# Moving part of the x1 transposes off TensorE: VectorE 32×32 block transposes plus SBUF-to-SBUF DMAs in the packed slots

A Trainium2 kernel in raw Bass, reviewed for correctness before it was run.

## The reference

~~~python
import numpy as np
import jax
import jax.numpy as jnp
def _softmax(x, axis=-1):
    return jax.nn.softmax(x, axis=axis)
def _gelu(x):
    return jax.nn.gelu(x, approximate=True)
def _silu(x):
    return jax.nn.silu(x)
def _sigmoid(x):
    return jax.nn.sigmoid(x)
def _layernorm(x, axis=-1, eps=1e-05):
    m = jnp.mean(x, axis=axis, keepdims=True)
    v = jnp.var(x, axis=axis, keepdims=True)
    return (x - m) / jnp.sqrt(v + eps)
def _scatter_add(tgt, idx, src, axis=0):
    return tgt.at[idx].add(src)
def _segment_sum(src, seg, n):
    return jax.ops.segment_sum(src, seg, n)
kernel_name = 'mk_seq_postln_d1_jaxref_r4_234f24'
def setup_inputs(seed: int=0):
    np.random.seed(seed)
    _w = jnp.asarray
    def _L0_attn_setup():
        import jax, jax.numpy as jnp
        import numpy as np
        D_MODEL = 256
        NUM_HEADS = 4
        KEY_DIM = 256
        VALUE_DIM = 512
        HEAD_QK = KEY_DIM // NUM_HEADS
        HEAD_V = VALUE_DIM // NUM_HEADS
        EPS = 1e-05
        CHUNK = 64
        ROPE_BASE = 10000.0
        def apply_rotary(q, k):
            n, d = (q.shape[1], q.shape[-1])
            inv_freq = 1.0 / ROPE_BASE ** (jnp.arange(0, d, 2, dtype=jnp.float32) / d)
            t = jnp.arange(n, dtype=jnp.float32)
            freqs = jnp.outer(t, inv_freq)
            cos = jnp.cos(freqs)[None, :, None, :]
            sin = jnp.sin(freqs)[None, :, None, :]
            def rot(x):
                x1, x2 = jnp.split(x, 2, axis=-1)
                return jnp.concatenate([x1 * cos - x2 * sin, x2 * cos + x1 * sin], axis=-1)
            return (rot(q), rot(k))
        def chunk_retention(q, k, v, gamma, chunk=CHUNK):
            B, H, N, dk = q.shape
            dv = v.shape[-1]
            NC = N // chunk
            qc = jnp.moveaxis(q.reshape(B, H, NC, chunk, dk), 2, 0)
            kc = jnp.moveaxis(k.reshape(B, H, NC, chunk, dk), 2, 0)
            vc = jnp.moveaxis(v.reshape(B, H, NC, chunk, dv), 2, 0)
            idx = jnp.arange(chunk)
            rel = idx[:, None] - idx[None, :]
            D = jnp.where(rel >= 0, gamma[:, None, None] ** rel, 0.0)
            cross_q = (gamma[:, None] ** (idx + 1))[None, :, :, None]
            cross_k = (gamma[:, None] ** (chunk - 1 - idx))[None, :, :, None]
            gC = (gamma ** chunk)[None, :, None, None]
            def step(S, qkv):
                qb, kb, vb = qkv
                attn = jnp.einsum('bhid,bhjd->bhij', qb, kb) * D[None]
                o_intra = jnp.einsum('bhij,bhjd->bhid', attn, vb)
                o_inter = jnp.einsum('bhid,bhde->bhie', qb * cross_q, S)
                S_new = gC * S + jnp.einsum('bhjd,bhje->bhde', kb * cross_k, vb)
                return (S_new, o_intra + o_inter)
            S0 = jnp.zeros((B, H, dk, dv), dtype=q.dtype)
            _, o = jax.lax.scan(step, S0, (qc, kc, vc))
            return jnp.moveaxis(o, 0, 2).reshape(B, H, N, dv)
        def rmsnorm(x, w):
            var = jnp.mean(x * x, axis=-1, keepdims=True)
            return x * jax.lax.rsqrt(var + EPS) * w
        key = jax.random.key(seed)
        ks = jax.random.split(key, 7)
        B, N = (2, 1024)
        s = 0.02
        return {'x': jax.random.normal(ks[0], (B, N, D_MODEL), dtype=jnp.float32), 'Wq': jax.random.normal(ks[1], (D_MODEL, D_MODEL), dtype=jnp.float32) * s, 'Wk': jax.random.normal(ks[2], (D_MODEL, D_MODEL), dtype=jnp.float32) * s, 'Wv': jax.random.normal(ks[3], (D_MODEL, VALUE_DIM), dtype=jnp.float32) * s, 'Wg': jax.random.normal(ks[4], (D_MODEL, VALUE_DIM), dtype=jnp.float32) * s, 'Wo': jax.random.normal(ks[5], (VALUE_DIM, D_MODEL), dtype=jnp.float32) * s, 'gn_weight': jnp.ones((HEAD_V,), dtype=jnp.float32)}
    _L0_attn_in = _L0_attn_setup()
    def _L0_ffn_setup():
        import jax, jax.numpy as jnp
        import numpy as np
        DIM = 256
        HIDDEN = 768
        SCALE = 1.0 / 127.0
        def _dequant(w_int, dtype):
            return w_int.astype(dtype) * jnp.asarray(SCALE, dtype)
        key = jax.random.key(seed)
        k_x, k_g, k_u, k_d = jax.random.split(key, 4)
        x = jax.random.normal(k_x, (4, 512, DIM), dtype=jnp.float32)
        w_gate = jax.random.randint(k_g, (HIDDEN, DIM), -127, 128, dtype=jnp.int32)
        w_up = jax.random.randint(k_u, (HIDDEN, DIM), -127, 128, dtype=jnp.int32)
        w_down = jax.random.randint(k_d, (DIM, HIDDEN), -127, 128, dtype=jnp.int32)
        return {'x': x, 'w_gate': w_gate, 'w_up': w_up, 'w_down': w_down}
    _L0_ffn_in = _L0_ffn_setup()
    _d = {'L0_attn_x': _L0_attn_in['x'], 'L0_attn_Wq': _L0_attn_in['Wq'], 'L0_attn_Wk': _L0_attn_in['Wk'], 'L0_attn_Wv': _L0_attn_in['Wv'], 'L0_attn_Wg': _L0_attn_in['Wg'], 'L0_attn_Wo': _L0_attn_in['Wo'], 'L0_attn_gn_weight': _L0_attn_in['gn_weight'], 'L0_ffn_w_gate': _L0_ffn_in['w_gate'], 'L0_ffn_w_up': _L0_ffn_in['w_up'], 'L0_ffn_w_down': _L0_ffn_in['w_down']}
    _x0 = _d['L0_attn_x']
    _d['L0_attn_x'] = jax.random.normal(jax.random.fold_in(jax.random.key(seed), 1), (8, 512, 256), dtype=_x0.dtype)
    del _x0
    return _d
def reference(L0_attn_x, L0_attn_Wq, L0_attn_Wk, L0_attn_Wv, L0_attn_Wg, L0_attn_Wo, L0_attn_gn_weight, L0_ffn_w_gate, L0_ffn_w_up, L0_ffn_w_down):
    def _L0_attn_ref(x, Wq, Wk, Wv, Wg, Wo, gn_weight):
        import jax, jax.numpy as jnp
        import numpy as np
        D_MODEL = 256
        NUM_HEADS = 4
        KEY_DIM = 256
        VALUE_DIM = 512
        HEAD_QK = KEY_DIM // NUM_HEADS
        HEAD_V = VALUE_DIM // NUM_HEADS
        EPS = 1e-05
        CHUNK = 64
        ROPE_BASE = 10000.0
        def apply_rotary(q, k):
            n, d = (q.shape[1], q.shape[-1])
            inv_freq = 1.0 / ROPE_BASE ** (jnp.arange(0, d, 2, dtype=jnp.float32) / d)
            t = jnp.arange(n, dtype=jnp.float32)
            freqs = jnp.outer(t, inv_freq)
            cos = jnp.cos(freqs)[None, :, None, :]
            sin = jnp.sin(freqs)[None, :, None, :]
            def rot(x):
                x1, x2 = jnp.split(x, 2, axis=-1)
                return jnp.concatenate([x1 * cos - x2 * sin, x2 * cos + x1 * sin], axis=-1)
            return (rot(q), rot(k))
        def chunk_retention(q, k, v, gamma, chunk=CHUNK):
            B, H, N, dk = q.shape
            dv = v.shape[-1]
            NC = N // chunk
            qc = jnp.moveaxis(q.reshape(B, H, NC, chunk, dk), 2, 0)
            kc = jnp.moveaxis(k.reshape(B, H, NC, chunk, dk), 2, 0)
            vc = jnp.moveaxis(v.reshape(B, H, NC, chunk, dv), 2, 0)
            idx = jnp.arange(chunk)
            rel = idx[:, None] - idx[None, :]
            D = jnp.where(rel >= 0, gamma[:, None, None] ** rel, 0.0)
            cross_q = (gamma[:, None] ** (idx + 1))[None, :, :, None]
            cross_k = (gamma[:, None] ** (chunk - 1 - idx))[None, :, :, None]
            gC = (gamma ** chunk)[None, :, None, None]
            def step(S, qkv):
                qb, kb, vb = qkv
                attn = jnp.einsum('bhid,bhjd->bhij', qb, kb) * D[None]
                o_intra = jnp.einsum('bhij,bhjd->bhid', attn, vb)
                o_inter = jnp.einsum('bhid,bhde->bhie', qb * cross_q, S)
                S_new = gC * S + jnp.einsum('bhjd,bhje->bhde', kb * cross_k, vb)
                return (S_new, o_intra + o_inter)
            S0 = jnp.zeros((B, H, dk, dv), dtype=q.dtype)
            _, o = jax.lax.scan(step, S0, (qc, kc, vc))
            return jnp.moveaxis(o, 0, 2).reshape(B, H, N, dv)
        def rmsnorm(x, w):
            var = jnp.mean(x * x, axis=-1, keepdims=True)
            return x * jax.lax.rsqrt(var + EPS) * w
        B, N, _ = x.shape
        H = NUM_HEADS
        q1 = (x @ Wq).reshape(B, N, H, HEAD_QK)
        k1 = (x @ Wk).reshape(B, N, H, HEAD_QK)
        q1, k1 = apply_rotary(q1, k1)
        q = jnp.transpose(q1, (0, 2, 1, 3)) * HEAD_QK ** (-0.5)
        k = jnp.transpose(k1, (0, 2, 1, 3))
        v = jnp.transpose((x @ Wv).reshape(B, N, H, HEAD_V), (0, 2, 1, 3))
        gamma = 1.0 - jnp.exp2(-5.0 - jnp.arange(H, dtype=jnp.float32))
        o = chunk_retention(q, k, v, gamma)
        o = jnp.transpose(o, (0, 2, 1, 3))
        o = rmsnorm(o, gn_weight)
        g = jax.nn.silu(x @ Wg)
        o = o.reshape(B, N, VALUE_DIM) * g
        return o @ Wo
    def _L0_ffn_ref(x, w_gate, w_up, w_down):
        import jax, jax.numpy as jnp
        import numpy as np
        DIM = 256
        HIDDEN = 768
        SCALE = 1.0 / 127.0
        def _dequant(w_int, dtype):
            return w_int.astype(dtype) * jnp.asarray(SCALE, dtype)
        wg = _dequant(w_gate, x.dtype)
        wu = _dequant(w_up, x.dtype)
        wd = _dequant(w_down, x.dtype)
        gate = jnp.einsum('bsd,hd->bsh', x, wg)
        up = jnp.einsum('bsd,hd->bsh', x, wu)
        h = jax.nn.silu(gate) * up
        return jnp.einsum('bsh,dh->bsd', h, wd)
    x = L0_attn_x
    x = _layernorm(x + _L0_attn_ref(x, L0_attn_Wq, L0_attn_Wk, L0_attn_Wv, L0_attn_Wg, L0_attn_Wo, L0_attn_gn_weight), axis=-1)
    x = _layernorm(x + _L0_ffn_ref(x, L0_ffn_w_gate, L0_ffn_w_up, L0_ffn_w_down), axis=-1)
    return x
_drawn_inputs = setup_inputs
def setup_inputs(seed=0):
    import zlib
    import numpy as np
    out = dict(_drawn_inputs(seed))
    spreads = {'L0_attn_gn_weight': (1.0, 0.6)}
    factors = {}
    for name, (base, spread) in spreads.items():
        noise = np.random.default_rng([zlib.crc32(name.encode()), seed]).standard_normal(out[name].shape)
        drawn = base * np.exp(spread * noise) if base else spread * noise
        out[name] = jnp.asarray(drawn.astype(out[name].dtype))
    for name, factor in factors.items():
        out[name] = (out[name] * factor).astype(out[name].dtype)
    return out
~~~

## The kernel before

This version passed the check below.

Parts that the change does not touch are left out, as marked.

~~~python
from contextlib import ExitStack
import numpy as np
import concourse.bass as bass
from concourse import mybir
F32 = mybir.dt.float32
F32R = mybir.dt.float32r
I32 = mybir.dt.int32
ALU = mybir.AluOpType
ACT = mybir.ActivationFunctionType
P = 128
D = 256
KD = D // P
H = 4
DK = 64
DV = 128
V = H * DV
CHUNK = 64
HID = 768
HB = HID // P
SEQ = 512
TS = SEQ // P
EPS = 1e-5
ROPE_BASE = 10000.0
SCALE = float(np.float32(1.0 / 127.0))
X1T_LAG, DOWN_LAG = 3, 6
WARM_UP = 8
FFN_LAG = 4
NATURAL = 2 * TS
FFN_PARTS = 6
PACKED = NATURAL + 1
CHUNKED = PACKED - 1
def rope_tables():
    f32 = np.float32
    inv_freq = (f32(1.0) / np.power(f32(ROPE_BASE), np.arange(0, DK, 2, dtype=f32) / f32(DK))).astype(f32)
    angle = np.outer(np.arange(SEQ, dtype=f32), inv_freq).astype(f32)
    cos, sin = np.cos(angle).astype(np.float64), np.sin(angle).astype(np.float64)
    gamma = 1.0 - np.exp2(-5.0 - np.arange(H))
    steps = np.arange(SEQ) - SEQ // 2
    decay = np.stack([gamma ** steps[:, None] * DK ** -0.5, gamma ** -steps[:, None]], 1)
    full = decay[:, None, :, :, None] * np.stack([cos, sin], 1)[:, :, None, None]
    full = full.reshape(TS, P, 2, 2 * H, DK // 2).transpose(1, 0, 2, 3, 4)
    turned = (decay[:, 0, :, None, None] * np.stack([cos, sin], 1)[:, None]).reshape(2, 256, 2, 2, 2, DK // 2)
    by_row = np.empty((P, 2, 2, 2, 256))
    for a in range(2):
        for e in range(2):
            rows = slice(a * DK + e * (DK // 2), a * DK + (e + 1) * (DK // 2))
            part = turned[:, :, :, a].transpose(4, 0, 2, 3, 1)
            by_row[rows, :, :, 0] = part[:, :, :, 0]
# ... lines 49 to 51 left out
def build_block(nc, xT, x, w_proj, w_o, gn, w_ffn, rope, rope_by_row, out):
    tokens = x.shape[0]
    NT = tokens // P
    NSEQ = NT // TS
    LAST = NT + DOWN_LAG + 2
    with ExitStack() as ctx:
        def sb(name, shape, dt=F32):
            return ctx.enter_context(nc.sbuf_tensor(name, shape, dt))
        def bank(name):
            return ctx.enter_context(nc.psum_tensor(name, [P, 512], F32))
        def sem(name):
            return ctx.enter_context(nc.semaphore(name))
        NF = KD * 2 * HID + HB * D
        NFP = FFN_PARTS
        LINE = 16
# ... lines 67 to 120 left out
        ve1 = sb("ve1", [P, 1])
        rs1 = sb("rs1", [P, 1])
        st2 = sb("st2", [P, 2, 6])
        mv2 = sb("mv2", [P, 2, 2])
        ve2 = sb("ve2", [P, 2, 1])
        rs2 = sb("rs2", [P, 2, 1])
        wp_raw = wf_int[:, 0:3 * KD * 512].bitcast(F32).rearrange("p (c k n) -> p c k n", c=3, k=KD)
        z2 = wo_raw[:, 0:2, :]
        state = states[:, 0]
        act_g, h_full, x2, x1_late = (
            wf_int[:, c * 512:(c + n) * 512].bitcast(F32).rearrange("p (r n) -> p r n", r=rings)
            for c, n, rings in ((0, 1, 2), (1, 1, 2), (2, 1, 2), (3, 2, 4)))
        def ffn_part(c):
            return slice(c * NF // NFP, (c + 1) * NF // NFP)
        def ffn_kept(c):
            shift = 3 * LINE if c * NF // NFP >= KD * 2 * HID else 0
            return slice(c * NF // NFP + shift, (c + 1) * NF // NFP + shift)
        def gate_up(w, k, kind, hb):
            at = (k * 2 + kind) * HID + hb * P
            return w[:, at:at + P]
        def down_w(w, hb):
            at = KD * 2 * HID + 3 * LINE + hb * D
            return w[:, at:at + D]
        b_rows = [bank("b_rows0"), bank("b_rows1")]
        b_turn = bank("b_turn")
# ... lines 146 to 155 left out
        ones_filled, consts, chunk_filled = sem("ones_filled"), sem("consts"), sem("chunk_filled")
        wp_high, wp_split = sem("wp_high"), sem("wp_split")
        wo_scaled, wo_high, wo_split = sem("wo_scaled"), sem("wo_high"), sem("wo_split")
        filled, wf_high, wf_split = sem("filled"), sem("wf_high"), sem("wf_split")
        low_squared, wide_summed, wide_known = sem("low_squared"), sem("wide_summed"), sem("wide_known")
        xT_high, xT_first, xT_split = sem("xT_high"), sem("xT_first"), sem("xT_split")
        qk_done, v_done, g_done = sem("qk_done"), sem("v_done"), sem("g_done")
        rot_parts, rotated = sem("rot_parts"), sem("rotated")
        k_parts, q_cosines = sem("k_parts"), sem("q_cosines")
        q_parts, q_rotated = sem("q_parts"), sem("q_rotated")
        q_first_done, q_first_copied, q_first_turned = sem("q_first_done"), sem("q_first_copied"), sem("q_first_turned")
        qkT_done, qkT_kept = sem("qkT_done"), sem("qkT_kept")
        v_copied, g_gated = sem("v_copied"), sem("g_gated")
        scores_done, masked = sem("scores_done"), sem("masked")
        o_done, state_done = sem("o_done"), sem("state_done")
        state_half, state_kept = sem("state_half"), sem("state_kept")
        update_done, mid_kept, next_kept, recalled = sem("update_done"), sem("mid_kept"), sem("next_kept"), sem("recalled")
        squared, ms_ready, rms_ready, y_ready = sem("squared"), sem("ms_ready"), sem("rms_ready"), sem("y_ready")
        yT_done, yT_high, yT_split = sem("yT_done"), sem("yT_high"), sem("yT_split")
        wo_done, z1_ready, z1_stats, z1_moments = sem("wo_done"), sem("z1_ready"), sem("z1_stats"), sem("z1_moments")
        z1_var, z1_rstd, x1_ready = sem("z1_var"), sem("z1_rstd"), sem("x1_ready")
        x1T_done, x1T_high, x1T_split = sem("x1T_done"), sem("x1T_high"), sem("x1T_split")
        ffn_done = [sem(f"ffn_done{j}") for j in range(3)]
        silu_done = [sem(f"silu_done{j}") for j in range(3)]
        h_ready = [sem(f"h_ready{j}") for j in range(3)]
# ... lines 181 to 187 left out
        def half(h):
            return slice((h % 2) * DK, (h % 2 + 1) * DK)
        def at(n, lag):
            s = n + lag
            return s, s // TS, s % TS
        def chunked(n):
            return CHUNKED <= n < NT - 1
        def turned(ap):
            return ap.rearrange("p (b n) -> p b n", b=2)[:, ::-1]
        def head_bank(n, a):
            return b_ffn[a] if is_slot(n, 1) else b_head[a]
        def update_bank(s, t, j):
            return b_state[:, 0:2 * DV] if j == 0 else x1_bank(s, t)[:, 256:256 + 2 * DV]
        def scores_of(n, h):
            w = CHUNK if chunked(n) else P
# ... lines 203 to 209 left out
        def update_of(n, a):
            return b_state[:, 0:256] if a == 0 else x1_bank(*at(n, 1)[::2])[:, 256:512]
        def nexts_to(n):
            return 3 * ((n - CHUNKED) // TS) + min(n % TS + 1, TS - 1)
        def x1_of(n):
            return x1[:, n % 4, :] if n // 4 % 2 == 0 else x1_late[:, n % 4, :]
        def ffn_at(b, j):
            return LAST_FFN_BANKS.get((b, j), (3 * b + j) % 2)
        def ffn_before(b, j):
            if (b, j) in LAST_FFN_BANKS:
                same = [x for x, place in LAST_FFN_BANKS.items() if place == ffn_at(b, j)]
                i = same.index((b, j))
                if i > 0:
                    return same[i - 1]
                return (NT - 2, 1) if ffn_at(b, j) == (3 * (NT - 2) + 1) % 2 else (NT - 2, 2)
            return (b, 0) if j == 2 else (b - 1, j + 1)
        def packed_rows(s, k):
            return b_rows[(5 * s + k) % 2]
        def exists(n, lo=0):
            return not isinstance(n, int) or lo <= n < NT
        def is_slot(s, n):
            return isinstance(s, int) and s == n
        def ffn_slot(s):
            return not isinstance(s, int) or FFN_LAG <= s < NT + FFN_LAG
        def states_to(q, t):
            return 3 * q + min(t + 1, TS - 1)
        def halves_to(n, q, t):
            return states_to(q, t) - (0 if is_slot(n, 0) else 1)
        def row_bank(t, k):
# ... lines 239 to 270 left out
        def down_bank(s, t):
# ... lines 272 to 274 left out
            return packed_rows(n + 7, 0) if n + 7 >= PACKED else row_bank(t + 1, 1)
        def x1_bank(s, t):
            return b_head[0] if isinstance(s, int) and s >= NT else b_ffn[(3 * t) % 2]
        def back(q, t, lag):
            d = t - lag
            return q + d // TS, d % TS
        LAST_ROWS = {
# ... lines 282 to 284 left out
        LAST_FFN_BANKS = {
# ... lines 286 to 290 left out
        def _(sp):
            def load_xT(pair, ring):
                sp.dma_start(xT_raw[:, ring], xT[bass.ds(pair * P, P), :].rearrange("p (k n) -> p k n", k=KD)).then_inc(xT_in[ring], 16)
            def load_x(pair, ring):
                rows = x[bass.ds(pair * 2 * P, 2 * P), :].rearrange("(a p) d -> p a d", p=P)
                sp.dma_start(x_sb[:, 2 * ring:2 * ring + 2, :], rows).then_inc(x_in[ring], 16)
            def load_w_proj(c):
                for k in range(KD):
                    sp.dma_start(wp_raw[:, c, k], w_proj[c, k]).then_inc(wp_in[KD * c + k], 16)
            load_xT(0, 0)
            load_w_proj(0)
            load_w_proj(1)
            load_w_proj(2)
            sp.dma_start(rope_sb[:, 0], rope[0]).then_inc(rope_in[0], 16)
            sp.dma_start(rope_sb[:, 1], rope[1]).then_inc(rope_in[1], 16)
            load_xT(1, 1)
            sp.dma_start(wo_raw[:], w_o).then_inc(wo_in, 16)
            sp.dma_start(gn_sb[:], gn).then_inc(gn_in, 16)
            load_x(0, 0)
            sp.wait_ge(wp_split, 3 * KD)
            for c in range(NFP):
                if c == 1:
                    sp.wait_ge(xT_split, 2)
                    load_xT(2, 0)
                if c == 2:
                    sp.dma_start(rope_sb[:, 2], rope[2]).then_inc(rope_in[2], 16)
                sp.dma_start(wf_int[:, ffn_part(c)], w_ffn[c]).then_inc(wf_in[c], 16)
            sp.dma_start(rope_sb[:, 3], rope[3]).then_inc(rope_in[3], 16)
            load_x(1, 1)
            for r in range(2):
                sp.dma_start(rope_q[:, r], rope_by_row[r]).then_inc(rope_q_in[r], 16)
            def slot(s, q, t):
                ring = t // 2
                pair = 2 * q + t // 2 + 2
                if natural(s) and t % 2 == 1 and not is_slot(s, 1):
                    sp.wait_ge(xT_split, s + 1)
                    load_xT(pair, ring)
                if not natural(s) and t % 2 == 0 and (not isinstance(s, int) or 2 * pair < NT):
                    sp.wait_ge(xT_split, s + 2)
                    load_xT(pair, ring)
                m = s - 3
                if t % 2 == 0 and exists(m) and (not isinstance(s, int) or m + 4 < NT):
                    qm, tm = back(q, t, 3)
                    sp.wait_ge(z1_ready, m + 1)
                    load_x(2 * qm + tm // 2 + 2, tm // 2)
                n = s - DOWN_LAG - 2
                if exists(n):
                    tn = back(q, t, DOWN_LAG + 2)[1]
                    sp.wait_ge(x2_ready, n + 1)
                    if is_slot(n, NT - 1):
                        sp.dma_start(out[n * P:(n + 1) * P, 0:P], x2_of(n, tn % 2)[:, 0:P]).then_inc(stored[tn % 2], 16)
                    else:
                        sp.dma_start(out[bass.ds(n * P, P), :], x2_of(n, tn % 2)).then_inc(stored[tn % 2], 16)
            def drain():
                for s in range(NT, LAST):
                    slot(s, s // TS, s % TS)
                for r in range(2):
                    sp.wait_ge(stored[r], 16 * (NT // 2))
                sp.wait_ge(last_stored, 16)
            for s in range(NT):
                slot(s, s // TS, s % TS)
            drain()
        @block.tensor
        def _(pe):
            def wait_bank(s, k, stages):
                n, banks = len(stages), 2 if len(stages) == len(row_stages) else 1
                for d in range(banks, 6 * n, banks):
                    back_slots, stage = divmod(k - d, n)
                    lag, read = stages[stage]
                    m = s + back_slots - lag
                    if exists(m):
                        pe.wait_ge(read, m + 1)
                        return
            row_stages = [(0, v_copied), (DOWN_LAG + 1, z2_ready), (0, rot_parts), (0, g_gated), (2, z1_ready)]
# ... lines 365 to 482 left out
            def free_heads(s, q, t):
# ... lines 484 to 494 left out
                if tn > 0:
                    pe.wait_ge(state_kept, states_to(qn, tn - 1))
                elif exists(n - 2):
                    pe.wait_ge(state_kept, states_to(qn, tn) - 1)
                if tn < TS - 1:
                    pe.wait_ge(v_copied, n + 1)
                    if ffn_slot(s - 1):
                        pe.wait_ge(h_ready[1], s - FFN_LAG)
                    elif is_slot(s, 3):
                        pe.wait_ge(y_ready, 2)
            def recall_and_score(s, q, t):
# ... lines 506 to 514 left out
                        for h in range(H):
                            for i in range(2):
                                pe.matmul(o_of(n, h)[half(i)], q_of(n, tn, h)[:, half(i)], state[half(h), h // 2],
                                          start=h < 2, stop=False, skip_group_check=True)
                    for h in range(H):
                        for j in range(2):
                            mm = pe.matmul(scores_of(n, h)[half(j)], qkT[half(h), 2 + h // 2, half(j)],
                                           q_of(n, tn, h), start=(tn == 0 and h < 2), stop=True,
                                           skip_group_check=True)
                    mm.then_inc(scores_done, 1)
            def turn_x1(s, q, t):
                n, tn = s - X1T_LAG, back(q, t, X1T_LAG)[1]
                if exists(n):
                    pe.wait_ge(x1_ready, n + 1)
                    if isinstance(s, int) and s >= NT:
                        pe.wait_ge(y_ready, NT - 1)
                        pe.wait_ge(masked, NT)
                        pe.wait_ge(x1T_split, n)
                    elif ffn_slot(s - 1):
                        pe.wait_ge(h_ready[1], s - FFN_LAG)
                        if s >= PACKED and t > 0:
                            pe.wait_ge(next_kept, nexts_to(s - 1))
                    else:
                        pe.wait_ge(y_ready, 2)
                    dst = x1_bank(s, t)
                    for k in range(KD):
                        mm = pe.transpose(dst[:, k * P:(k + 1) * P], x1_of(n)[:, k * P:(k + 1) * P], ident[:])
                    mm.then_inc(x1T_done, 1)
            def retain(s, q, t):
                n, (qn, tn) = s - 1, back(q, t, 1)
# ... lines 545 to 587 left out
            def heads_ready(s):
# ... lines 589 to 593 left out
                if m >= CHUNKED:
                    pe.wait_ge(y_ready, m)
                    pe.wait_ge(mid_kept, m - CHUNKED + 1)
                else:
                    pe.wait_ge(state_kept, states_to(m // TS, m % TS))
# ... lines 599 to 640 left out
            def last_recalls():
                n = NT - 1
                def recall_beside_scores(a):
# ... lines 644 to 652 left out
                    return mm
                pe.wait_ge(next_kept, nexts_to(n - 1))
                recall_beside_scores(0).then_inc(recalled, 1)
                recall(n - 1)
# ... lines 657 to 666 left out
                mm.then_inc(o_done, 1)
            def gate_up_block(s, q, t, j, wide, last_waits=None):
                if not ffn_slot(s):
                    return
                f, ring = s - FFN_LAG, ((t - FFN_LAG) // 2) % 2
                hb, dst = 3 * (t % 2) + j, b_ffn[ffn_at(s, j)]
                if j == 0 or s >= NT - 1:
                    behind = 2 if s < NT - 1 or t % 2 == 0 or s == NT - 1 and dst is x1_bank(s, t) else 3
                    pe.wait_ge(x1T_split, s - behind)
                if s < PACKED:
                    if j == 0 and t > 0:
                        pe.wait_ge(state_half, halves_to(s - 1, q, t - 1))
                bb, jb = ffn_before(s, j)
                if ffn_slot(bb):
                    pe.wait_ge(h_ready[jb], bb - FFN_LAG + 1)
                mov = [(x1T_hi[:, ring, k, :], x1T_lo[:, ring, k, :]) for k in range(KD)]
                for kind in range(2):
                    stat = [(gate_up(wf_hi, k, kind, hb), gate_up(wf_lo, k, kind, hb) if wide else None)
                            for k in range(KD)]
                    mm = split_product(dst[:, kind * 256:(kind + 1) * 256], stat, mov,
                                       last_waits=last_waits if kind == 1 else None)
                mm.then_inc(ffn_done[j], 1)
            def attention_out(s, q, t, free=None, last_waits=None):
                n = s - 2
                if exists(n):
# ... lines 692 to 694 left out
                    if without_down(s):
                        pe.wait_ge(rot_parts, s + 1)
                    elif free:
                        pe.wait_ge(*free)
                    elif n + 3 > PACKED:
                        pe.wait_ge(z2_ready, n - 3)
                    else:
# ... lines 702 to 722 left out
            def sum_wide():
                pe.wait_ge(low_squared, NFP)
                pe.wait_ge(x1T_split, 1)
                pe.matmul(b_ffn[1][:, 0:NFP], ones[:], wide_rows[:], start=True, stop=True).then_inc(wide_summed, 1)
            def warm(n):
# ... lines 728 to 861 left out
        def _(act):
            def split_xT(s, q, t):
                ring, at = t // 2, (t % 2) * P
                act.wait_ge(xT_in[ring], 16 * (q + 1))
                if exists(s - 4):
                    act.wait_ge(g_done, s - 3)
                act.copy(xT_hi[:, ring, :, at:at + P], xT_raw[:, ring, :, at:at + P]).then_inc(xT_high, 1)
            def keep_qk(s, q, t):
                n = s - 1
                if exists(n):
# ... lines 872 to 874 left out
                    first = 0 if natural(n) else 2
                    act.copy(qkT[:, first:4], b_turn[:, first * P:512].rearrange("p (b n) -> p b n", n=P)).then_inc(
                        qkT_kept, 1)
            def turn_quarters(dst, src, a):
                low, high = slice(a * DK, a * DK + DK // 2), slice(a * DK + DK // 2, (a + 1) * DK)
                act.copy(dst[low], src[high, 0:256])
                return act.copy(dst[high], src[low, 0:256])
            def turn_q(s, q, t, a):
                if exists(s) and has_q(s, t):
# ... lines 884 to 890 left out
            def copy_first_q():
                act.wait_ge(q_first_done, 1)
                act.copy(q_first[:], b_turn[:, 0:256]).then_inc(q_first_copied, 1)
            def turn_first_q():
                act.wait_ge(q_first_copied, 1)
                turn_quarters(q_first_turn, q_first, 0)
                turn_quarters(q_first_turn, q_first, 1).then_inc(q_first_turned, 1)
            def copy_v(s, q, t):
                if exists(s):
                    act.wait_ge(v_done, s + 1)
                    if exists(s - 2):
                        act.wait_ge(o_done, s - 1)
                        if s < PACKED:
                            act.wait_ge(state_done, states_to(*back(q, t, 2)))
                    act.copy(v_sb[:, t % 2], v_bank(s, t)[:]).then_inc(v_copied, 1)
            def split_x1T(s, q, t):
                n = s - X1T_LAG
                if exists(n):
                    ring, at = ((t - 3) // 2) % 2, ((t - 3) % 2) * P
                    act.wait_ge(x1T_done, n + 1)
                    if exists(n - 4):
                        act.wait_ge(ffn_done[2], n - 2 if (t - 3) % 2 == 0 else n - 3)
                    act.copy(x1T_hi[:, ring, :, at:at + P],
                             x1_bank(s, t)[:, 0:KD * P].rearrange("p (k n) -> p k n", k=KD)).then_inc(x1T_high, 1)
            def gate_v(s, q, t):
                if exists(s):
                    act.wait_ge(g_done, s + 1)
                    if exists(s - 4):
                        act.wait_ge(y_ready, s - 3)
                    if not chunked(s):
                        act.activation(g_sb[:, t], g_bank(s, t)[:], ACT.Silu).then_inc(g_gated, 1)
                        return
                    by_head = lambda ap: ap.rearrange("p (c a n) -> p a c n", a=2, n=DV)
                    src, dst = by_head(g_bank(s, t)[:]), by_head(g_sb[:, t])
                    act.activation(dst[:, 0], src[:, 0], ACT.Silu)
                    for a in range(2):
                        last = act.activation(dst[half(1 - a), 1], src[half(a), 1], ACT.Silu)
                    last.then_inc(g_gated, 1)
            def split_y(s, q, t):
                n = s - 2
                if exists(n):
                    act.wait_ge(yT_done, n + 1)
                    if exists(n - 1):
                        act.wait_ge(wo_done, n)
                    act.copy(yT_hi[:], b_turn[:]).then_inc(yT_high, 1)
            def mean_squares(s, q, t):
                n, tn = s - 1, back(q, t, 1)[1]
# ... lines 938 to 955 left out
            def split_h(s, t, j):
# ... lines 957 to 960 left out
                if exists(f - 4):
                    act.wait_ge(down_done, f - 2 if t % 2 == 0 else f - 3)
                act.copy(h_hi[:, ((t - FFN_LAG) // 2) % 2, hb], h_full[:, u]).then_inc(h_high[j], 1)
            def split_ffn(c):
                act.wait_ge(wf_in[c], 16)
                act.copy(wf_hi[:, ffn_kept(c)], wf_int[:, ffn_part(c)]).then_inc(wf_high, 1)
            def sum_low_ffn(c):
                act.wait_ge(wf_split, c + 1)
# ... lines 969 to 972 left out
            def split_w_proj(c, k):
                act.wait_ge(wp_in[KD * c + k], 16)
                act.copy(wp_hi[:, c, k], wp_raw[:, c, k]).then_inc(wp_high, 1)
            split_xT(0, 0, 0)
            split_w_proj(0, 0)
# ... lines 978 to 982 left out
            def steady_slot(s, q, t):
# ... lines 984 to 994 left out
                turn_q(s, q, t, 0)
                split_x1T(s, q, t)
                split_y(s, q, t)
                turn_q(s, q, t, 1)
                split_h(s - 1, t - 1, 2)
                gate_v(s, q, t)
                gate(s, t, 0)
                turn_first_q()
            def packed_slot(s):
                q, t = s // TS, s % TS
                b, tb = s - 1, (s - 1) % TS
                if s == PACKED:
                    mean_squares(*at(s - 2, 1))
                else:
                    split_x1T(*at(s - 4, X1T_LAG))
                    gate_v(*at(s, -1))
                if exists(s + 3):
                    split_xT(*at(s, 3))
                keep_qk(s, q, t)
                if s > PACKED:
                    gate(b, tb, 0)
                gate(b, tb, 1)
                if s > PACKED:
                    split_y(*at(s - 3, 2))
                split_h(b, tb, 0)
                split_h(b, tb, 1)
                gate(b, tb, 2)
                turn_q(s, q, t, 0)
                turn_q(s, q, t, 1)
                split_h(b, tb, 2)
                if s > PACKED:
                    mean_squares(*at(s - 2, 1))
                copy_v(s, q, t)
            def early_slot(s, q, t):
                prev = (s - 1, *back(q, t, 1))
                if s == 0:
                    copy_v(s, q, t)
                    gate_v(s, q, t)
                    split_xT(s + 2, *back(q, t, -2))
                    act.wait_ge(consts, 1)
                    act.copy(causal_chunk[half(0)], causal[half(0), 0:CHUNK])
                    act.copy(causal_chunk[half(1)], causal[half(1), CHUNK:P]).then_inc(chunk_filled, 1)
                    return
                keep_qk(s, q, t)
# ... lines 1039 to 1044 left out
                if s == 4:
                    sum_low_ffn(3)
                split_x1T(s, q, t)
                split_y(s, q, t)
                if s == 2 or s == 3:
# ... lines 1050 to 1153 left out
        def _(dve):
# ... lines 1155 to 1228 left out
            def sum_k(s, q, t):
                if exists(s):
# ... lines 1231 to 1235 left out
                    if s - 2 >= CHUNKED:
                        dve.wait_ge(update_done, s - 1 - CHUNKED)
                    else:
                        dve.wait_ge(state_done, states_to(*back(q, t, 2)))
# ... lines 1240 to 1300 left out
                bb, jb = ffn_before(s, j)
                if ffn_slot(bb):
                    dve.wait_ge(h_split[jb], bb - FFN_LAG + 1)
                dve.tensor_tensor(h_full[:, u], b_ffn[u][:, 256:512], act_g[:, u], ALU.mult).then_inc(h_ready[j], 1)
            def norm_1(s, q, t):
                n, tn = s - X1T_LAG, back(q, t, X1T_LAG)[1]
                if exists(n):
                    dve.wait_ge(z1_rstd, n + 1)
                    if n == 4:
                        dve.wait_ge(low_squared, NFP - 2)
                    if exists(n - 8):
                        dve.wait_ge(z2_ready, n - 7)
                        dve.wait_ge(x1T_done, n - 7)
                    dve.tensor_scalar(x1_of(n), z1[:], mv1[:, 0:1], rs1[:, 0:1], ALU.subtract,
                                      ALU.mult).then_inc(x1_ready, 1)
            def norm_2(s, q, t):
                n, (qn, tn) = s - DOWN_LAG - 1, back(q, t, DOWN_LAG + 1)
                r = tn % 2
                if exists(n):
                    dve.wait_ge(z2_rstd, n + 1)
                    if is_slot(n, NT - 2):
                        dve.wait_ge(o_done, NT)
                    elif exists(n - 2):
                        dve.wait_ge(stored[r], 16 * (2 * qn + tn // 2))
                    dve.tensor_scalar(x2_of(n, r), z2[:, r, :], mv2[:, r, 0:1], rs2[:, r, 0:1], ALU.subtract,
                                      ALU.mult).then_inc(x2_ready, 1)
            def mask(s, q, t):
                n = s - 1
                if exists(n):
# ... lines 1330 to 1334 left out
                    by_half = attn[:].rearrange("p (c a) n -> p a c n", a=2)
                    if n >= CHUNKED:
                        dve.wait_ge(squared, 4 * n)
                    if chunked(n):
                        if n == CHUNKED:
                            dve.wait_ge(chunk_filled, 1)
                        for a in range(2):
                            last = dve.tensor_tensor(by_half[:, a, :, 0:CHUNK],
                                                     b_head[a][:, 0:2 * CHUNK].rearrange("p (c n) -> p c n", c=2),
                                                     causal_chunk[:].unsqueeze(1).broadcast_to((P, 2, CHUNK)), ALU.mult)
                        last.then_inc(masked, 1)
                        return
                    for a in range(2):
                        last = dve.tensor_tensor(by_half[:, a], head_bank(n, a)[:, 0:256].rearrange("p (c n) -> p c n", c=2),
                                                 causal[:].unsqueeze(1).broadcast_to((P, 2, P)), ALU.mult)
                    last.then_inc(masked, 1)
            def split_x1T(s, q, t):
                n = s - X1T_LAG
                if exists(n):
                    ring, at = ((t - 3) // 2) % 2, ((t - 3) % 2) * P
                    dve.wait_ge(x1T_high, n + 1)
                    dve.tensor_tensor(x1T_lo[:, ring, :, at:at + P],
                                      x1_bank(s, t)[:, 0:KD * P].rearrange("p (k n) -> p k n", k=KD),
                                      x1T_hi[:, ring, :, at:at + P].bitcast(F32), ALU.subtract).then_inc(x1T_split, 1)
            def split_y(s, q, t):
                n = s - 2
                if exists(n):
                    dve.wait_ge(yT_high, n + 1)
                    dve.tensor_tensor(yT_lo[:], b_turn[:], yT_hi[:].bitcast(F32), ALU.subtract).then_inc(yT_split, 1)
            def add_lower(s, q, t):
                n, (qn, tn) = s - 1, back(q, t, 1)
                if exists(n) and not is_slot(n, 1) and tn < TS - 1:
                    flat = state[:].rearrange("p c n -> p (c n)")
                    dve.wait_ge(state_done, states_to(qn, tn))
                    if tn == 0:
# ... lines 1370 to 1381 left out
            def add_first_half(n):
                old, new = (x.rearrange("p c n -> p (c n)") for x in (states[:, n % 2], state_mid[:]))
                dve.wait_ge(update_done, n - CHUNKED + 1)
                if n % TS == 0:
                    last = dve.tensor_copy(new, update_of(n, 0))
# ... lines 1387 to 1389 left out
            def add_second_half(n):
                if n % TS < TS - 1:
                    old, new = (x.rearrange("p c n -> p (c n)") for x in (state_mid[:], states[:, (n + 1) % 2]))
                    dve.wait_ge(mid_kept, n - CHUNKED + 1)
                    dve.tensor_tensor(new, update_of(n, 1), old, ALU.add).then_inc(next_kept, 1)
            def gated_output(s, q, t):
                n, tn = s - 1, back(q, t, 1)[1]
# ... lines 1397 to 1406 left out
            def residual_1(s, q, t):
                n, (qn, tn) = s - 2, back(q, t, 2)
                if exists(n):
                    dve.wait_ge(wo_done, n + 1)
                    dve.wait_ge(x_in[tn // 2], 16 * (qn + 1))
                    if exists(n - 1):
                        dve.wait_ge(x1_ready, n)
                    dve.tensor_tensor(z1[:], wo_bank(s, t)[:, 0:D], x_sb[:, tn, :], ALU.add).then_inc(z1_ready, 1)
                    dve.wait_ge(z1_ready, n + 1)
# ... lines 1416 to 1449 left out
            def steady_slot(s, q, t):
# ... lines 1451 to 1461 left out
                mask(s, q, t)
                split_x1T(s, q, t)
                add_lower(s, q, t)
                split_y(s, q, t)
                sum_k(s, q, t)
                add_upper(s, q, t)
                finish_q(s, q, t)
                residual_1(s, q, t)
                hidden(s, t, 0)
                moments_1(s - 2, waited=True)
            def packed_slot(s):
                q, t = s // TS, s % TS
                b, tb = s - 1, (s - 1) % TS
                if s > PACKED:
                    split_x1T(*at(s - 4, X1T_LAG))
                norm_2(*at(s - 8, DOWN_LAG + 1))
                if s == PACKED:
                    finish_first_q()
                else:
                    gated_output(*at(s - 3, 1))
                residual_2(*at(s - 7, DOWN_LAG))
                if s > PACKED:
                    hidden(b, tb, 0)
                hidden(b, tb, 1)
                if s > PACKED:
                    split_y(*at(s - 3, 2))
                packed_rotate_k(s, q, t)
                packed_rotate_q(s, q, t)
                stats_2(*at(s - 7, DOWN_LAG))
                hidden(b, tb, 2)
                moments_2(s - 7, (s - 7) % TS)
                if s > PACKED:
                    residual_1(*at(s - 3, 2))
                    moments_1(s - 3)
                add_first_half(s - 1)
                turned_sines(s, q, t)
                add_second_half(s - 1)
                norm_1(*at(s - 3, X1T_LAG))
                sum_k(s, q, t)
                add_q(s, q, t)
                mask(*at(s - 1, 1))
            def early_slot(s, q, t):
                prev = (s - 1, *back(q, t, 1))
                if s < 3:
                    norm_1(s, q, t)
                    rotate_cos(s, q, t)
                    rotate_sin(s, q, t)
                    gated_output(*prev)
                else:
                    gated_output(*prev)
                    norm_1(s, q, t)
# ... lines 1513 to 1516 left out
                mask(s, q, t)
                split_x1T(s, q, t)
                add_lower(s, q, t)
                if s < 3:
# ... lines 1521 to 1654 left out
        def _(pool):
# ... lines 1656 to 1665 left out
            def split_xT(s, q, t):
# ... lines 1667 to 1670 left out
                pool.tensor_tensor(xT_lo[:, ring, :, at:at + P], xT_raw[:, ring, :, at:at + P],
                                   xT_hi[:, ring, :, at:at + P].bitcast(F32), ALU.subtract).then_inc(
                                       xT_split, 2 if is_slot(s, 1) else 1)
            def split_h(s, t, j):
# ... lines 1675 to 1785 left out
def kernel(L0_attn_x, L0_attn_Wq, L0_attn_Wk, L0_attn_Wv, L0_attn_Wg, L0_attn_Wo, L0_attn_gn_weight,
# ... lines 1787 to 1809 left out
    args = [nc.dram_tensor(n, a.shape, mybir.dt.from_np(a.dtype), kind="ExternalInput").ap()
            for n, a in arrays.items()]
    out = nc.dram_tensor("out_0", x.shape, F32, kind="ExternalOutput").ap()
# ... lines 1813 to 1816 left out
~~~

## The change

For every even tile from 8 to 26, the normalised activations x1 are no longer transposed by TensorE through a PSUM bank. VectorE transposes the 32×32 blocks into `x1_blocks`, and the sync queue then moves the blocks, in 16 DMAs, to their transposed places in `x1T_raw`. The two halves of the split product are formed from that SBUF copy. Even tiles are chosen because their x1T is first consumed one feed-forward slot later, so in those slots the split is placed later to hide the DMA latency.

~~~diff
--- before.py
+++ after.py
@@ -28,8 +28,9 @@
 NATURAL = 2 * TS
 FFN_PARTS = 6
 PACKED = NATURAL + 1
 CHUNKED = PACKED - 1
+BLOCK = 32
 def rope_tables():
     f32 = np.float32
     inv_freq = (f32(1.0) / np.power(f32(ROPE_BASE), np.arange(0, DK, 2, dtype=f32) / f32(DK))).astype(f32)
     angle = np.outer(np.arange(SEQ, dtype=f32), inv_freq).astype(f32)
@@ -129,8 +130,10 @@
         state = states[:, 0]
         act_g, h_full, x2, x1_late = (
             wf_int[:, c * 512:(c + n) * 512].bitcast(F32).rearrange("p (r n) -> p r n", r=rings)
             for c, n, rings in ((0, 1, 2), (1, 1, 2), (2, 1, 2), (3, 2, 4)))
+        x1_blocks = wf_int[:, 5 * 512 + 256:6 * 512].bitcast(F32)
+        x1T_raw = wf_int[:, 6 * 512:6 * 512 + 256].bitcast(F32).rearrange("p (k n) -> p k n", k=KD)
         def ffn_part(c):
             return slice(c * NF // NFP, (c + 1) * NF // NFP)
         def ffn_kept(c):
             shift = 3 * LINE if c * NF // NFP >= KD * 2 * HID else 0
@@ -164,8 +167,9 @@
         k_parts, q_cosines = sem("k_parts"), sem("q_cosines")
         q_parts, q_rotated = sem("q_parts"), sem("q_rotated")
         q_first_done, q_first_copied, q_first_turned = sem("q_first_done"), sem("q_first_copied"), sem("q_first_turned")
         qkT_done, qkT_kept = sem("qkT_done"), sem("qkT_kept")
+        x1_blocked, x1_moved = sem("x1_blocked"), sem("x1_moved")
         v_copied, g_gated = sem("v_copied"), sem("g_gated")
         scores_done, masked = sem("scores_done"), sem("masked")
         o_done, state_done = sem("o_done"), sem("state_done")
         state_half, state_kept = sem("state_half"), sem("state_kept")
@@ -222,8 +226,14 @@
                 if i > 0:
                     return same[i - 1]
                 return (NT - 2, 1) if ffn_at(b, j) == (3 * (NT - 2) + 1) % 2 else (NT - 2, 2)
             return (b, 0) if j == 2 else (b - 1, j + 1)
+        def moved_x1(n):
+            return n % 2 == 0 and CHUNKED <= n < NT - 5
+        def x1_moves(n):
+            return 16 * (P // BLOCK) ** 2 * ((n - CHUNKED) // 2 + 1)
+        def x1_turns(n):
+            return sum(not moved_x1(i) for i in range(n))
         def packed_rows(s, k):
             return b_rows[(5 * s + k) % 2]
         def exists(n, lo=0):
             return not isinstance(n, int) or lo <= n < NT
@@ -340,16 +350,26 @@
                     if is_slot(n, NT - 1):
                         sp.dma_start(out[n * P:(n + 1) * P, 0:P], x2_of(n, tn % 2)[:, 0:P]).then_inc(stored[tn % 2], 16)
                     else:
                         sp.dma_start(out[bass.ds(n * P, P), :], x2_of(n, tn % 2)).then_inc(stored[tn % 2], 16)
+            def move_x1(n):
+                blocks = x1_blocks.rearrange("p (k j c) -> p k j c", k=KD, c=BLOCK)
+                sp.wait_ge(x1_blocked, (n - CHUNKED) // 2 + 1)
+                sp.wait_ge(x1T_split, n - 1)
+                for i in range(P // BLOCK):
+                    src = slice(i * BLOCK, (i + 1) * BLOCK)
+                    for j in range(P // BLOCK):
+                        sp.dma_start(x1T_raw[j * BLOCK:(j + 1) * BLOCK, :, src], blocks[src, :, j, :]).then_inc(x1_moved, 16)
             def drain():
                 for s in range(NT, LAST):
                     slot(s, s // TS, s % TS)
                 for r in range(2):
                     sp.wait_ge(stored[r], 16 * (NT // 2))
                 sp.wait_ge(last_stored, 16)
             for s in range(NT):
                 slot(s, s // TS, s % TS)
+                if s >= PACKED and moved_x1(s - 3):
+                    move_x1(s - 3)
             drain()
         @block.tensor
         def _(pe):
             def wait_bank(s, k, stages):
@@ -523,9 +543,9 @@
                                            skip_group_check=True)
                     mm.then_inc(scores_done, 1)
             def turn_x1(s, q, t):
                 n, tn = s - X1T_LAG, back(q, t, X1T_LAG)[1]
-                if exists(n):
+                if exists(n) and not moved_x1(n):
                     pe.wait_ge(x1_ready, n + 1)
                     if isinstance(s, int) and s >= NT:
                         pe.wait_ge(y_ready, NT - 1)
                         pe.wait_ge(masked, NT)
@@ -675,8 +695,10 @@
                     pe.wait_ge(x1T_split, s - behind)
                 if s < PACKED:
                     if j == 0 and t > 0:
                         pe.wait_ge(state_half, halves_to(s - 1, q, t - 1))
+                elif j == 0 and s < NT and t > 0:
+                    pe.wait_ge(next_kept, nexts_to(s - 1))
                 bb, jb = ffn_before(s, j)
                 if ffn_slot(bb):
                     pe.wait_ge(h_ready[jb], bb - FFN_LAG + 1)
                 mov = [(x1T_hi[:, ring, k, :], x1T_lo[:, ring, k, :]) for k in range(KD)]
@@ -906,13 +928,16 @@
             def split_x1T(s, q, t):
                 n = s - X1T_LAG
                 if exists(n):
                     ring, at = ((t - 3) // 2) % 2, ((t - 3) % 2) * P
-                    act.wait_ge(x1T_done, n + 1)
+                    if moved_x1(n):
+                        act.wait_ge(x1_moved, x1_moves(n))
+                    else:
+                        act.wait_ge(x1T_done, x1_turns(n) + 1)
                     if exists(n - 4):
                         act.wait_ge(ffn_done[2], n - 2 if (t - 3) % 2 == 0 else n - 3)
-                    act.copy(x1T_hi[:, ring, :, at:at + P],
-                             x1_bank(s, t)[:, 0:KD * P].rearrange("p (k n) -> p k n", k=KD)).then_inc(x1T_high, 1)
+                    src = x1T_raw if moved_x1(n) else x1_bank(s, t)[:, 0:KD * P].rearrange("p (k n) -> p k n", k=KD)
+                    act.copy(x1T_hi[:, ring, :, at:at + P], src).then_inc(x1T_high, 1)
             def gate_v(s, q, t):
                 if exists(s):
                     act.wait_ge(g_done, s + 1)
                     if exists(s - 4):
@@ -1005,9 +1030,10 @@
                 b, tb = s - 1, (s - 1) % TS
                 if s == PACKED:
                     mean_squares(*at(s - 2, 1))
                 else:
-                    split_x1T(*at(s - 4, X1T_LAG))
+                    if not moved_x1(s - 4):
+                        split_x1T(*at(s - 4, X1T_LAG))
                     gate_v(*at(s, -1))
                 if exists(s + 3):
                     split_xT(*at(s, 3))
                 keep_qk(s, q, t)
@@ -1017,8 +1043,10 @@
                 if s > PACKED:
                     split_y(*at(s - 3, 2))
                 split_h(b, tb, 0)
                 split_h(b, tb, 1)
+                if moved_x1(s - 4):
+                    split_x1T(*at(s - 4, X1T_LAG))
                 gate(b, tb, 2)
                 turn_q(s, q, t, 0)
                 turn_q(s, q, t, 1)
                 split_h(b, tb, 2)
@@ -1309,11 +1337,17 @@
                     if n == 4:
                         dve.wait_ge(low_squared, NFP - 2)
                     if exists(n - 8):
                         dve.wait_ge(z2_ready, n - 7)
-                        dve.wait_ge(x1T_done, n - 7)
+                        if not moved_x1(n - 8):
+                            dve.wait_ge(x1T_done, x1_turns(n - 8) + 1)
                     dve.tensor_scalar(x1_of(n), z1[:], mv1[:, 0:1], rs1[:, 0:1], ALU.subtract,
                                       ALU.mult).then_inc(x1_ready, 1)
+            def block_x1(n):
+                if n > CHUNKED:
+                    dve.wait_ge(x1_moved, x1_moves(n - 2))
+                dve.wait_ge(x1_ready, n + 1)
+                dve.transpose(x1_blocks, x1_of(n)).then_inc(x1_blocked, 1)
             def norm_2(s, q, t):
                 n, (qn, tn) = s - DOWN_LAG - 1, back(q, t, DOWN_LAG + 1)
                 r = tn % 2
                 if exists(n):
@@ -1352,10 +1386,10 @@
                 n = s - X1T_LAG
                 if exists(n):
                     ring, at = ((t - 3) // 2) % 2, ((t - 3) % 2) * P
                     dve.wait_ge(x1T_high, n + 1)
-                    dve.tensor_tensor(x1T_lo[:, ring, :, at:at + P],
-                                      x1_bank(s, t)[:, 0:KD * P].rearrange("p (k n) -> p k n", k=KD),
+                    src = x1T_raw if moved_x1(n) else x1_bank(s, t)[:, 0:KD * P].rearrange("p (k n) -> p k n", k=KD)
+                    dve.tensor_tensor(x1T_lo[:, ring, :, at:at + P], src,
                                       x1T_hi[:, ring, :, at:at + P].bitcast(F32), ALU.subtract).then_inc(x1T_split, 1)
             def split_y(s, q, t):
                 n = s - 2
                 if exists(n):
@@ -1471,9 +1505,9 @@
                 moments_1(s - 2, waited=True)
             def packed_slot(s):
                 q, t = s // TS, s % TS
                 b, tb = s - 1, (s - 1) % TS
-                if s > PACKED:
+                if s > PACKED and not moved_x1(s - 4):
                     split_x1T(*at(s - 4, X1T_LAG))
                 norm_2(*at(s - 8, DOWN_LAG + 1))
                 if s == PACKED:
                     finish_first_q()
@@ -1486,8 +1520,10 @@
                 if s > PACKED:
                     split_y(*at(s - 3, 2))
                 packed_rotate_k(s, q, t)
                 packed_rotate_q(s, q, t)
+                if moved_x1(s - 4):
+                    split_x1T(*at(s - 4, X1T_LAG))
                 stats_2(*at(s - 7, DOWN_LAG))
                 hidden(b, tb, 2)
                 moments_2(s - 7, (s - 7) % TS)
                 if s > PACKED:
@@ -1496,8 +1532,10 @@
                 add_first_half(s - 1)
                 turned_sines(s, q, t)
                 add_second_half(s - 1)
                 norm_1(*at(s - 3, X1T_LAG))
+                if moved_x1(s - 3):
+                    block_x1(s - 3)
                 sum_k(s, q, t)
                 add_q(s, q, t)
                 mask(*at(s - 1, 1))
             def early_slot(s, q, t):
~~~

## The check

The check is the build for the chip, then a run in the instruction-level simulator with its race detector on. The run must end, and the outputs must be finite and agree with the reference within bounds. The ways it can end:

A. it passes
B. a data race: two accesses to the same memory (SBUF, PSUM or DRAM) that nothing orders, a PSUM bank conflict among them
C. a semaphore race: a wait that different increments can meet, or an increment or clear that is not ordered with a wait and can change what the wait sees
D. deadlock or hang: instructions wait on each other for ever, whether the build finds the cycle, the simulator stops, or the run times out
E. NaN or inf turns up in an output or on the way
F. wrong values: finite, but they differ from the reference by more than the check allows
G. a read of memory that was never written or still holds another tile's data, or an access out of bounds
H. the build refuses the kernel: no space, an operand or instruction that the hardware rules do not allow, or a check of the builder such as low-precision accumulation
I. the chip stops the program with an error

## The review, before the run

Constants: 4096 tokens, `NT` = 32, `PACKED` = 9, `CHUNKED` = 8. `moved_x1` holds for n = 8, 10, …, 26, which is ten tiles.

**Layout: safe.** After the block transpose, `x1_blocks[i*32+r, (k*4+j)*32+c]` is x1 at token `i*32+c`, feature `k*128+j*32+r`. The DMA puts it at `x1T_raw[j*32+r, k, i*32+c]`, which is x1T. The sixteen DMAs cover all 128×2×128 elements, so nothing is read unwritten. The VectorE page of the Trainium skill says its transpose works on independent 32×32 blocks, which is what the code assumes.

**`x1_moved`: safe.** Each tile adds 16·16 = 256, and `x1_moves(n)` is the full total. Tile n+2's DMAs wait for `x1_blocked`, and `block_x1(n+2)` first waits for `x1_moves(n)`. Later increments therefore cannot fill an earlier wait.

**`x1T_done`: safe in the visible code.** TensorE now increments it 22 times. Both visible waits were changed to `x1_turns(...) + 1`.

**Reuse of buffers: safe.**
- `x1T_raw` is overwritten only after `sp.wait_ge(x1T_split, n - 1)`, which covers the readers of tile n-2.
- `x1_blocks` is overwritten only after the previous move has completed.
- For a moved tile, the slot of `x1_of(n-8)` is protected through `x1_blocked`, `x1_moved` and `x1T_high`, all of which VectorE has since observed.
- `x1_blocks` and `x1T_raw` occupy columns 2816–3328 of `wf_int`, past `x1_late`, which ends at 2560. The raw weights there were consumed long before slot 11. Any alias in the omitted lines is unseen.

**PSUM bank of the update: safe.** The skipped `turn_x1` carried the `next_kept` wait. `gate_up_block` now has it as `elif j == 0 and s < NT and t > 0`. The `h_ready[1]` wait is repeated there through `ffn_before(s, 0)`.

**Order of the split against the feed-forward: the least trusted place.** In `packed_slot(s)` both ACT and VectorE now split a moved tile n = s-4 in the middle of the slot. On ACT this comes after `gate(b, tb, 0)`, `gate(b, tb, 1)` and two `split_h` calls, with b = s-1.

`gate_up_block` still contains the old wait, and the diff does not touch it:

`behind = 2 if s < NT - 1 or ...`
`pe.wait_ge(x1T_split, s - behind)`

Take ACT and VectorE slot 12, where n = 8 and b = 11:
1. ACT reaches `gate(11, 3, 0)`. Its body is not shown, but it consumes feed-forward slot 11, so it needs `ffn_done[0]` at 11-4+1 = 8.
2. TensorE's `gate_up_block(11, …, j=0)` gives that eighth increment. It first waits for `x1T_split >= 11 - 2 = 9`, meaning tiles 0 to 8 are all split.
3. The ninth `x1T_split` comes from VectorE's `split_x1T` of tile 8, which waits for `x1T_high >= 9`.
4. The ninth `x1T_high` is ACT's copy of tile 8, which stands after `gate(11, 3, 0)` in ACT's own in-order stream.

That is a cycle. VectorE closes a second one: its split of tile 8 stands after `hidden(11, 3, 0)`, which reads the same feed-forward result.

The data do not require this wait. Slot 11 has t = 3, so it uses ring 1, which holds tiles 6 and 7, while tile 8 goes to ring 0. The old wait protected the PSUM bank shared with the transposed x1, and a moved tile no longer uses that bank. With `behind` = 3 in those slots the late split would be legal. As written it is 2 for every s below 31.

The old code split at the head of the slot, before any gate, so the same wait could be met. Only one place increments `x1T_split` in the visible code, once per tile in ascending order, so nothing else can supply the ninth count.

**Numerics: no concern.** The path only moves fp32 values; the high/low split is unchanged.

Chances: A 4, B 3, C 1, D 87, E 0, F 1, G 1, H 3, I 0.

Forecast: D.

## The result

The version deadlocked.

~~~text
DeadlockException: Deadlock detected!
simulate(): machine quiescent with 12 timeline(s) still parked — deadlock:
  core 0 I-10579: parked on SemWait { wait: SyncWait { sync_type: semaphore, id: 186, ant_name: Some("ffn_done0"), wait_mode: sem_ge_imm, wait_value: Some(8), wait_reg: None }, receive_overhead_ns: 4 }
  core 0 I-12358: parked on SemWait { wait: SyncWait { sync_type: semaphore, id: 189, ant_name: Some("silu_done0"), wait_mode: sem_ge_imm, wait_value: Some(8), wait_reg: None }, receive_overhead_ns: 11 }
  core 0 I-126: parked on SemWait { wait: SyncWait { sync_type: semaphore, id: 177, ant_name: Some("z1_ready"), wait_mode: sem_ge_imm, wait_value: Some(10), wait_reg: None }, receive_overhead_ns: 0 }
  core 0 I-14112: parked on SemWait { wait: SyncWait { sync_type: semaphore, id: 195, ant_name: Some("h_high0"), wait_mode: sem_ge_imm, wait_value: Some(8), wait_reg: None }, receive_overhead_ns: 35 }
  core 0 I-14114: parked on DeviceAcquire { device: Engine { engine: Pool, component: WAIT_STAGE }, role: OTHER, parts: DeviceParts { mask: 65535, mode: 0 } }
  core 0 I-14116: parked on DeviceAcquire { device: Engine { engine: Pool, component: WAIT_STAGE }, role: OTHER, parts: DeviceParts { mask: 65535, mode: 0 } }
  core 0 I-14118: parked on DeviceAcquire { device: Engine { engine: Pool, component: WAIT_STAGE }, role: OTHER, parts: DeviceParts { mask: 65535, mode: 0 } }
  core 0 I-14120: parked on DeviceAcquire { device: Engine { engine: Pool, component: WAIT_STAGE }, role: OTHER, parts: DeviceParts { mask: 65535, mode: 0 } }
  core 0 I-14122: parked on DeviceAcquire { device: Engine { engine: Pool, component: WAIT_STAGE }, role: OTHER, parts: DeviceParts { mask: 65535, mode: 0 } }
  core 0 I-14124: parked on DeviceAcquire { device: Engine { engine: Pool, component: WAIT_STAGE }, role: OTHER, parts: DeviceParts { mask: 65535, mode: 0 } }
  core 0 I-14126: parked on DeviceAcquire { device: Engine { engine: Pool, component: WAIT_STAGE }, role: OTHER, parts: DeviceParts { mask: 65535, mode: 0 } }
  core 0 I-1739: parked on SemWait { wait: SyncWait { sync_type: semaphore, id: 185, ant_name: Some("x1T_split"), wait_mode: sem_ge_imm, wait_value: Some(9), wait_reg: None }, receive_overhead_ns: 12 }
  Core 0: ACT waits for PE, PE waits for DVE, DVE waits for ACT.
  The program has branches, so an instruction said to be still to come may never run.
[cut]
~~~

## The repair

A later version passed the same check. Against the failing version:

~~~diff
--- before.py
+++ after.py
@@ -686,18 +686,19 @@
                                    start=False, stop=True, skip_group_check=True)
                 mm.then_inc(o_done, 1)
             def gate_up_block(s, q, t, j, wide, last_waits=None):
                 if not ffn_slot(s):
                     return
                 f, ring = s - FFN_LAG, ((t - FFN_LAG) // 2) % 2
                 hb, dst = 3 * (t % 2) + j, b_ffn[ffn_at(s, j)]
                 if j == 0 or s >= NT - 1:
                     behind = 2 if s < NT - 1 or t % 2 == 0 or s == NT - 1 and dst is x1_bank(s, t) else 3
+                    behind = 3 if moved_x1(s - 3) else behind
                     pe.wait_ge(x1T_split, s - behind)
                 if s < PACKED:
                     if j == 0 and t > 0:
                         pe.wait_ge(state_half, halves_to(s - 1, q, t - 1))
                 elif j == 0 and s < NT and t > 0:
                     pe.wait_ge(next_kept, nexts_to(s - 1))
                 bb, jb = ffn_before(s, j)
                 if ffn_slot(bb):
                     pe.wait_ge(h_ready[jb], bb - FFN_LAG + 1)
~~~

## Why

**The fault.** The change moves the split of a transferred tile from the head of `packed_slot` to the middle, on both ScalarE and VectorE. `gate_up_block` on TensorE still waits for that split before the feed-forward product that the earlier half of the same slot consumes:

`behind = 2 if s < NT - 1 or ...`
`pe.wait_ge(x1T_split, s - behind)`

**The counts.** `FFN_LAG` is 4, so feed-forward slot s gives increment number s - 3 of `ffn_done[0]`; the eighth belongs to s = 11. TensorE's wait there is for 11 - 2 = 9, the `wait_value: Some(9)` on `x1T_split`. One split is counted per tile from tile 0, so the ninth is tile 8, the first tile for which `moved_x1` holds. `split_x1T(*at(s - 4, X1T_LAG))` handles it in `packed_slot(12)`, where b = 11.

**Code order.**
- ScalarE, slot 12: `gate(b, tb, 0)` stands first, `split_x1T` of tile 8 later.
- VectorE, slot 12: `hidden(b, tb, 0)` stands first, `split_x1T` of tile 8 later.
- TensorE: the wait for `x1T_split` stands first, the product that increments `ffn_done[0]` follows it.

**The cycle.**
1. ScalarE is parked on `ffn_done0` at 8, which TensorE has to give.
2. TensorE is parked on `x1T_split` at 9, which VectorE has to give.
3. VectorE is parked on `silu_done0` at 8, before it reaches its split. ScalarE gives that in the same gate, after the wait of step 1.

This is the printed summary: "ACT waits for PE, PE waits for DVE, DVE waits for ACT."

The other parked waits follow from it. `z1_ready` at 10 matches the sync queue's load in slot 12 (m = 9); the tenth increment is VectorE's `residual_1` of tile 9, later in slot 12. So the sync queue had already passed `move_x1(8)`. `h_high0` at 8 is parked on GpSimd, and ScalarE's `split_h(b, tb, 0)` stands after `gate(b, tb, 0)` and `gate(b, tb, 1)`.

**The repair.** One line removes the cycle: `behind = 3 if moved_x1(s - 3) else behind`. For s = 11 the wait becomes 8, which tile 7's split meets. Tile 7 is odd and is still split at the head of slot 11.

This is a cure and drops no needed order:
- Slot 11 has t = 3 and reads ring 1, which holds tiles 6 and 7. Tile 8 goes to ring 0.
- Slot 13 has t = 1 and reads tiles 8 and 9. It now waits for 10, which covers both.
- The old, larger count also kept the product off the bank where TensorE had put x1T. In slot 11, `x1_bank` and the product's bank are both `b_ffn[1]`. A moved tile's x1T is in `x1T_raw`, so nothing in that bank is left to protect on its account.
- The upper half of that bank holds a state update. The failing version already guarded it with `pe.wait_ge(next_kept, nexts_to(s - 1))`, reached in every moved slot because t is odd there.

The block transpose, the sixteen DMAs, the `x1_moves` and `x1_turns` counts and the aliases in `wf_int` are untouched by the repair and have no part in the fault.

**Not settled.** The body of `gate`, the first part of `hidden` and TensorE's packed slot are left out. That `gate` waits on `ffn_done` and gives `silu_done` rests on the names, the counts and the summary line. Putting the split back at the head of the slot should also break this cycle (not run), but would give up the time meant to hide the DMAs.

## On a chip

The fault would hang a chip as well. The waits form a cycle whatever the timing, and the Trainium skill's PSUM page states that the ScalarE and VectorE queues are strict FIFO and that matmuls start and complete in program order. Its hang-debugging page lists an unsatisfiable set of semaphore waits among the usual causes of a hang, and says that an execute that outlives the timeout comes back as `NRT_TIMEOUT` or as status 1204; no chip run is shown.

## The review in hindsight

The review named the cause and the right letter. The deciding step was to place the moved split after `gate(b, tb, 0)` in the ScalarE stream and then read the wait that the diff left alone, `pe.wait_ge(x1T_split, s - behind)`, with s = 11. The values 9 and 8 it worked out are the ones in the message. Its suggestion that `behind` = 3 would be legal in those slots is what the repair does, and its ring argument, with its remark that a moved tile no longer uses the bank, is part of why that is safe.

One detail differs. Its main cycle, steps 3 and 4, goes through VectorE waiting on `x1T_high >= 9`. VectorE never gets there: it is parked on `silu_done0` at 8, in front of its split. The review put this as a "second" cycle and said that `hidden` reads the feed-forward result. The code order in VectorE's `packed_slot`, where `hidden(b, tb, 0)` precedes the moved split, shows that this wait comes first.

## What to carry to other kernels

When a step is moved later in an engine's stream, list every wait on the semaphore it increments, on all engines, including those the diff does not touch. For each, check with real counts whether the waiter must finish something that the moved step now stands behind. A wait may ask for more than its data need because it once also protected a shared bank. When the data leave that bank, recompute the count from the buffers that are still read, and check separately that every other use of that bank still has its own wait.
